# A change to a kernel

A Trainium2 kernel in Tile for eight cores. Each change is traced through the code before it is run; then its result is given, and at the end why.

## The inputs

From the reference program:

~~~python
kernel_name = 'mk_adj_resnorm_d4_adj_512_b93380'
~~~

The reference program's inputs, by name, type and shape, before any split over the cores:

~~~text
x: bfloat16 [2708, 512]
adj: bfloat16 [2708, 2708]
L0_gnn_W: bfloat16 [512, 512]
L0_gnn_b: bfloat16 [512]
L1_gnn_W_Q: bfloat16 [512, 512]
L1_gnn_W_K: bfloat16 [512, 512]
L1_gnn_W_V: bfloat16 [512, 512]
L2_gnn_Wq: bfloat16 [512, 512]
L2_gnn_bq: bfloat16 [512]
L2_gnn_Wk: bfloat16 [512, 512]
L2_gnn_bk: bfloat16 [512]
L2_gnn_Wv: bfloat16 [512, 512]
L2_gnn_bv: bfloat16 [512]
L3_gnn_W: bfloat16 [512, 512]
L3_gnn_b: bfloat16 [512]
~~~

## The kernel

This version passes the check below. Parts that the changes do not touch are left out, as marked.

~~~python
import math
from concourse import mybir
import concourse.bass as bass
from concourse.libnrt import PhysicalAddress
from concourse.masks import make_identity
from concourse.replica_groups import get_dma_mask_from_physical, logical_to_physical_core_id
F32 = mybir.dt.float32
BF = mybir.dt.bfloat16
HF = mybir.dt.float16
ALU = mybir.AluOpType
ACTF = mybir.ActivationFunctionType
AX = mybir.AxisListType
N = 2708
D = 512
R = 8
L = 339
W = (128, 128, 83)
O = (0, 128, 256)
T = 3
W2 = W[2]
W2L = N - (R - 1) * L - O[2]
REM = N - 2 * R * 128
KU = (R, R, -(-REM // 128))
KT = sum(KU)
KBASE = (0, R, 2 * R)
KL = REM - (KU[2] - 1) * 128
PAD = KT * 128 - N
CB = (0, R * 128, 2 * R * 128)
CW = (R * 128, R * 128, REM)
SL = D // R
ISQ = 1.0 / math.sqrt(D)
GROUPS = [list(range(8))]
MESH = ("core_a", "core_b", "hbm")
def input_shard_spec():
    return {
        "L0_gnn_W": (MESH, None),
        "L1_gnn_W_K": (MESH, None),
        "L2_gnn_Wk": (None, MESH),
        "L2_gnn_Wv": (MESH, None),
    }
def kernel(tc, ins, outs):
# ... lines 42 to 44 left out
    with (
# ... lines 46 to 48 left out
        tc.tile_pool(name="dram", bufs=1, space=bass.MemoryType.DRAM) as dram,
# ... lines 50 to 53 left out
    ):
        nc.scalar.preload_act_table_set("natural_log_exp_and_others")
        def load_w(key, name, tag, eng=nc.sync):
            pool, bufs = (big, 3) if tag == "PT" else (cst, 1)
            w = pool.tile([128, 4, D], BF, name=name, tag=tag, bufs=bufs)
            eng.dma_start(out=w[:], in_=ins[key].rearrange("(c p) d -> p c d", p=128))
            return w
        def load_s(eng, key, name):
            w = cst.tile([SL, D], BF, name=name)
            eng.dma_start(out=w[:], in_=ins[key][:, :])
            return w
        wks = load_s(nc.scalar, "L1_gnn_W_K", "wks")
        wq = load_w("L1_gnn_W_Q", "wq", "r0", nc.scalar)
        A = big.tile([128, T, N], BF, name="A")
# ... lines 68 to 74 left out
        X = [big.tile([128, KU[u], D], BF, name=f"X{u}", tag=f"V{u}") for u in range(T)]
        xr = x[0:R * L - L, :].rearrange("(r l) d -> l r d", l=L)
        def load_x(u, h):
            r0, r1 = (0, 4) if h == 0 else (4, 7)
            nc.sync.dma_start(out=X[u][:, r0:r1, :], in_=xr[O[u]:O[u] + 128, r0:r1, :])
            if h == 1:
                b = 7 * L + O[u]
                nc.sync.dma_start(out=X[u][:, 7, :], in_=x[b:b + 128, :])
        load_x(0, 0)
        nc.vector.memset(X[2][:, KU[2] - 1, :], 0.0)
        xl = big.tile([128, T, D], BF, name="xl")
        bb = cst.tile([128, 3, D], BF, name="bb")
        def behind(ap):
            gate = dram.tile([1, 1], F32, name="gate")
            nc.sync.dma_start(out=gate[:], in_=ap)
        def load_x2():
            for r in range(R):
                src, n, dst = r * L + O[2], (W2L if r == R - 1 else W2), r * W2
                while n:
                    k, p = divmod(dst, 128)
                    m = min(n, 128 - p)
                    nc.sync.dma_start(out=X[2][p:p + m, k, :], in_=x[src:src + m, :])
                    src, dst, n = src + m, dst + m, n - m
        def load_rest():
            nc.sync.dma_start(out=xl[:, 0:2, :], in_=x[bass.ds(row0, 256), :].rearrange("(t p) d -> p t d", p=128))
            nc.sync.dma_start(out=xl[0:W2L, 2, :], in_=x[bass.ds(row0 + O[2], W2L), :])
            nc.sync.dma_start(out=xl[W2L:W2, 2, :], in_=x[bass.ds(row4, W2 - W2L), :])
            for i, key in enumerate(("L0_gnn_b", "L2_gnn_bv", "L3_gnn_b")):
                nc.sync.dma_start(out=bb[:, i, :], in_=ins[key].rearrange("(o d) -> o d", o=1).to_broadcast([128, D]))
        idb = cst.tile([128, 128], BF, name="idb")
        make_identity(nc, idb[:])
        idh = cst.tile([128, 128], HF, name="idh")
        nc.gpsimd.tensor_copy(idh[:], idb[:])
        idf = cst.tile([128, 128], F32, name="idf")
        nc.gpsimd.tensor_copy(idf[:], idb[:])
        ones = cst.tile([1, 128], BF, name="ones")
        nc.vector.memset(ones[:], 1.0)
        onesf = cst.tile([1, 128], F32, name="onesf")
        nc.vector.memset(onesf[:], 1.0)
        eps = cst.tile([128, 2], F32, name="eps")
        nc.vector.memset(eps[:, 0:1], 1e-5)
        nc.vector.memset(eps[:, 1:2], 1e-8)
        w0t = cst.tile([128, 4, SL], BF, name="w0t")
        pack1 = cst.tile([128, 2 * SL + 1], F32, name="pack1")
        pack = cst.tile([128, 8, SL], BF, name="pack")
        dg = cst.tile([128, T, 2], F32, name="dg")
        nc.vector.memset(dg[:], 1.0)
        def spread(dst, src, pattern):
            with tc.collective(replica_groups=GROUPS, shared_outs=[dst], sems=1) as cc:
                inc = cc.remote_dma_broadcast_einops(dst, src, remote_sem=cc.sems[0], repeat=pattern)
                cc.wait_inc(cc.sems[0], inc, acquire=[dst])
        dve, act = nc.vector.tensor_copy, nc.scalar.copy
        Ar = big.tile([128, T, REM + PAD], BF, name="Ar")
        nc.vector.memset(Ar[:, :, REM:REM + PAD], 0.0)
        AT = big.tile([128, KT, L], BF, name="AT")
        SPLIT = 1000
        def degree(t):
            w = W[t]
            junk = wk.tile([128, N + PAD], BF, name="junk", tag="Pt")
            n = SPLIT if t == 2 else N
            nc.vector.tensor_scalar(out=junk[0:w, 0:n], in0=A[0:w, t, 0:n], scalar1=1.0, scalar2=0.0, op0=ALU.mult,
                                    op1=ALU.add, accum_out=dg[0:w, t, 0:1])
            if n < N:
                nc.scalar.activation(junk[0:w, n:N], A[0:w, t, n:N], ACTF.Copy, accum_out=dg[0:w, t, 1:2])
        def inv_sqrt_degree(t):
            if t == 2:
                nc.vector.tensor_tensor(out=dg[:, t, 0:1], in0=dg[:, t, 0:1], in1=dg[:, t, 1:2], op=ALU.add)
            nc.scalar.activation(lnd[:, t:t + 1], dg[:, t, 0:1], ACTF.Ln, bias=eps[:, 1:2])
            nc.scalar.activation(dis[:, t:t + 1], lnd[:, t:t + 1], ACTF.Exp, scale=-0.5)
        def pack_rest(t):
            w = W[t]
            nc.gpsimd.tensor_copy(Ar[0:w, t, 0:7 * W2].rearrange("p (r f) -> p r f", r=7),
                                  A[0:w, t, 0:7 * L].rearrange("p (r l) -> p r l", r=7)[:, :, O[2]:L])
            nc.gpsimd.tensor_copy(Ar[0:w, t, 7 * W2:REM], A[0:w, t, 7 * L + O[2]:N])
        def transpose_a(t, u, cp, pool=tpp):
            w = W[t]
            ps = pool.tile([128, R, 128], BF, name="tpA", tag={tpp: "tp", sp: "s", accp: "acc"}[pool])
            for j in range(KU[u]):
                src = A[0:w, t, j * L + O[u]:j * L + O[u] + 128] if u < 2 else Ar[0:w, t, j * 128:j * 128 + 128]
                nc.tensor.transpose(ps[:, j, 0:w], src, idb[0:w, 0:w])
            cp(AT[:, KBASE[u]:KBASE[u] + KU[u], O[t]:O[t] + w], ps[:, 0:KU[u], 0:w])
        def transpose_s(src, dst):
            ps = accp.tile([128, 4, SL], BF, name="tpS", tag="acc")
            for c in range(4):
                nc.tensor.transpose(ps[:, c, :], src[:, c * 128:(c + 1) * 128], idb[0:SL, 0:SL])
            nc.scalar.copy(dst, ps[:])
        wqt = big.tile([128, 4, D], BF, name="wqt", tag="PT", bufs=3)
        qs = cst.tile([128, 4], F32, name="qs")
        def transpose_q(c):
            ps = accp.tile([128, D], BF, name="tpW", tag="acc")
            for r in range(4):
                nc.tensor.transpose(ps[:, r * 128:(r + 1) * 128], wq[:, r, c * 128:(c + 1) * 128], idb[:])
            nc.scalar.activation(wqt[:, c, :], ps[:], ACTF.Copy, accum_out=qs[:, c:c + 1])
        dis = cst.tile([128, T], F32, name="dis")
        lnd = cst.tile([128, T], F32, name="lnd")
        disg = [cst.tile([128, R, 1], F32, name=f"disg{u}") for u in range(2)]
        disd = dram.tile([R, W2], F32, name="disd")
        disr = cst.tile([128, KU[2]], F32, name="disr")
        w0g = cst.tile([128, R, 4, SL], BF, name="w0g", tag="G2")
        wkt = cst.tile([128, 4, SL], BF, name="wkt")
        qb = wk.tile([128, 4, 128], BF, name="qb", tag="vl")
        g = {}
        def g1_mean():
            nc.gpsimd.tensor_scalar(out=qs[:], in0=qs[:], scalar1=-1.0 / D, scalar2=None, op0=ALU.mult)
            for c in range(4):
                nc.gpsimd.tensor_scalar(out=qb[:, c, :], in0=idb[:], scalar1=0.0, scalar2=qs[:, c:c + 1],
                                        op0=ALU.mult, op1=ALU.add)
        def g1_product():
            g["p"] = accp.tile([128, 4, SL], F32, name="gps", tag="acc")
            for m in range(4):
                for c in range(4):
                    nc.tensor.matmul(g["p"][:, m, :], lhsT=wqt[:, c, m * 128:(m + 1) * 128], rhs=wkt[:, c, :],
                                     start=(c == 0), stop=False)
                for c in range(4):
                    nc.tensor.matmul(g["p"][:, m, :], lhsT=qb[:, c, :], rhs=wkt[:, c, :], start=False, stop=(c == 3))
        def scale_x(k0, k1):
            for k in range(k0, k1):
                u = 0 if k < R else 1 if k < 2 * R else 2
                j, m = k - KBASE[u], KL if k == KT - 1 else 128
                s = disg[u][0:m, j, :] if u < 2 else disr[0:m, j:j + 1]
                nc.vector.tensor_scalar(out=X[u][0:m, j, :], in0=X[u][0:m, j, :], scalar1=s, scalar2=None,
                                        op0=ALU.mult)
        def xk(k, c):
            u = 0 if k < R else 1 if k < 2 * R else 2
            return X[u][:, k - KBASE[u], c * 128:(c + 1) * 128]
        with tc.collective(replica_groups=GROUPS, shared_outs=[disg[0][:], disg[1][:], disd[:]], sems=3) as cc:
            def send_dis(t):
                if t < 2:
                    return cc.remote_dma_broadcast_einops(disg[t][:], dis[:, t:t + 1], remote_sem=cc.sems[t],
                                                          repeat="R p f -> S p R f")
                return cc.remote_dma_broadcast_einops(disd[:], dis[0:W2, 2:3], remote_sem=cc.sems[2],
                                                      repeat="R p f -> S R (p f)")
# ... lines 207 to 242 left out
        def load_dis():
            nc.sync.dma_start(out=disr[:, 0:KU[2] - 1],
                                in_=dflat[0:(KU[2] - 1) * 128].rearrange("(k p) -> p k", p=128))
            nc.sync.dma_start(out=disr[0:KL, KU[2] - 1:KU[2]],
                                in_=dflat[(KU[2] - 1) * 128:REM].rearrange("(p k) -> p k", k=1))
        gm = cst.tile([128, 2], F32, name="gm")
        gx = cst.tile([1, 1], F32, name="gx")
        pack1g = cst.tile([128, R, 2 * SL + 1], F32, name="pack1g")
        def g1_absmax():
            nc.vector.tensor_reduce(out=gm[:, 0:1], in_=g["p"][:], op=ALU.max, axis=AX.XY, apply_absolute_value=True)
        def g1_max():
            g["m"] = accp.tile([128, 128], F32, name="mps", tag="acc")
            nc.tensor.matmul(g["m"][0:1, :], lhsT=gm[:, 0:1], rhs=idf[:], start=True, stop=True)
            nc.vector.tensor_reduce(out=gx[:], in_=g["m"][0:1, :], op=ALU.max, axis=AX.X)
            nc.vector.tensor_scalar(out=gx[:], in0=gx[:], scalar1=1e-30, scalar2=None, op0=ALU.max)
# ... lines 258 to 272 left out
        hps = [sp.tile([128, 256], F32, name="hps", tag="s") for c in range(4)]
        def hidden(k0, k1):
            for k in range(k0, k1):
                for c in range(4):
                    nc.tensor.matmul(hps[c][:], lhsT=xk(k, c), rhs=AT[:, k, 0:256],
                                     start=(k == 0), stop=(k == KT - 1))
# ... lines 279 to 287 left out
        wk2s = cst.tile([128, 4, SL], BF, name="wk2s")
        nc.sync.dma_start(out=wk2s[:], in_=ins["L2_gnn_Wk"].rearrange("(c p) s -> p c s", p=128))
        bq4 = cst.tile([4, 128], BF, name="bq4")
# ... lines 291 to 301 left out
        for t in range(T):
            r = wk.tile([128, D], F32, name="res")
            nc.vector.tensor_tensor(out=r[0:W[t], :], in0=xl[0:W[t], t, :], in1=bb[0:W[t], 0, :], op=ALU.add)
            res.append(r)
        h0 = big.tile([128, 4, L], BF, name="h0")
        for c in range(4):
            (dve, act)[c % 2](h0[:, c, 0:256], hps[c][:])
        G1 = cst.tile([128, 4, R, SL], HF, name="G1")
        smax = cst.tile([128, 2], F32, name="smax")
        ratio = cst.tile([128, R], F32, name="ratio")
        srs = pack1g[:, :, 2 * SL:2 * SL + 1]
        nc.vector.tensor_reduce(out=smax[:, 0:1], in_=srs, op=ALU.max, axis=AX.XY)
        sc1 = cst.tile([128, 1], F32, name="sc1")
        nsc1 = cst.tile([128, 1], F32, name="nsc1")
# ... lines 316 to 326 left out
        def layernorm(xp, t, odt, name, ebias=None, st=None):
            w = W[t]
            mv = wk.tile([128, 2], F32, name="mv")
            rs = wk.tile([128, 2], F32, name="rs")
            if st is None:
                st = wk.tile([128, 1, 6], F32, name="st")
                nc.vector.bn_stats(out=st[0:w, 0, :], in_=xp[0:w, :])
            nc.vector.bn_aggr(out=mv[0:w, :], in_=st[0:w, :, :].rearrange("p a b -> p (a b)"))
            nc.scalar.activation(rs[0:w, 0:1], mv[0:w, 1:2], ACTF.Ln,
                                 bias=eps[0:w, 0:1] if ebias is None else ebias)
            nc.scalar.activation(rs[0:w, 1:2], rs[0:w, 0:1], ACTF.Exp, scale=-0.5)
            def end():
                xn = wk.tile([128, D], odt, name=name, tag="x", bufs=6)
                nc.vector.tensor_scalar(out=xn[0:w, :], in0=xp[0:w, :], scalar1=mv[0:w, 0:1], scalar2=rs[0:w, 1:2],
                                        op0=ALU.subtract, op1=ALU.mult)
                return xn
            return end
        xs = {1: {}, 2: {}, 3: {}}
        hts = {1: {}, 2: {}, 3: {}}
        def transpose_x(layer, t):
            w = W[t]
            wp = w + w % 2
            ps = tpp.tile([128, 4, wp], HF, name="tpX", tag="tp")
            for c in range(4):
                nc.tensor.transpose(ps[:, c, 0:w], xs[layer][t][0:w, c * 128:(c + 1) * 128], idh[0:w, 0:w])
            ht = wk.tile([128, 4, w], HF, name="ht", tag=f"ht{t}", bufs=2)
            nc.scalar.copy(ht[:], ps[:, :, 0:w])
            hts[layer][t] = ht
        def project(ht, t, w):
            ps = sp.tile([128, D], F32, name="pj", tag="s")
            for c in range(4):
                nc.tensor.matmul(ps[0:W[t], :], lhsT=ht[:, c, :], rhs=w(c), start=(c == 0), stop=(c == 3))
            return ps
        Hs, Vs, tts, vls = {}, {}, {}, {}
        def send_h(layer, u):
            H = big.tile([128, R, 4, W[u]], HF, name=f"H{layer}{u}", tag=f"H{u}")
            Hs[layer, u] = H
            spread(H[:], hts[layer][u][:], "R p c f -> S p R c f")
        def send_v(layer, u):
            if layer not in Vs:
                Vs[layer] = [big.tile([128, KU[i], D], BF, name=f"V{layer}{i}", tag=f"{'H' if layer == 3 else 'V'}{i}")
                             for i in range(T)]
            V, vl = Vs[layer], vls[layer, u]
            if u < 2:
                spread(V[u][:], vl[:], "R p f -> S p R f")
                return
            nc.vector.memset(V[2][:, KU[2] - 1, :], 0.0)
            vd = dram.tile([R * W2, D], BF, name="vd")
            spread(vd[:], vl[0:W2, :], "R p f -> S (R p) f")
            n = (KU[2] - 1) * 128
            nc.sync.dma_start(out=V[2][:, 0:KU[2] - 1, :], in_=vd[0:n, :].rearrange("(k p) d -> p k d", p=128))
            nc.sync.dma_start(out=V[2][0:KL, KU[2] - 1, :], in_=vd[n:REM, :])
        G2 = cst.tile([128, 4, R, SL], BF, name="G2")
        crl = cst.tile([1, SL], F32, name="crl")
        crow = cst.tile([128, 4], F32, name="crow")
        crd = dram.tile([R, SL], F32, name="crd")
        packg = cst.tile([128, R, 8, SL], BF, name="packg")
        def left(layer, t):
            w, ht = W[t], hts[layer][t]
            ps = accp.tile([128, 4, w], F32, name="tt", tag="acc")
            for c in range(4):
                for k in range(4):
                    gk = (G1 if layer == 1 else G2)[:, k, 2 * c:2 * c + 2, :]
                    nc.tensor.matmul(ps[:, c, :], lhsT=gk, rhs=ht[:, k, :], start=(k == 0), stop=(k == 3))
            tt = wk.tile([128, 4, w], HF if layer == 1 else BF, name="tt", tag=f"tt{t}", bufs=1)
            if layer == 1:
                act(tt[:], ps[:])
            else:
                nc.vector.scalar_tensor_tensor(out=tt[:], in0=ps[:], scalar=ISQ / 2,
                                               in1=crow[:].unsqueeze(2).to_broadcast([128, 4, w]),
                                               op0=ALU.mult, op1=ALU.add)
            tts[layer, t] = tt
        def values(layer, t):
            w = W[t]
            ps = project(hts[layer][t], t, (lambda c: wv[:, c, :]) if layer == 1 else (lambda c: packg[:, :, c, :]))
            vl = wk.tile([128, D], BF, name="vl")
            if layer == 1:
                nc.scalar.copy(vl[0:w, :], ps[0:w, :])
            else:
                nc.vector.tensor_tensor(out=vl[0:w, :], in0=ps[0:w, :], in1=bb[0:w, 1, :], op=ALU.add)
            vls[layer, t] = vl
        def end0(t):
            w = W[t]
            ps = sp.tile([128, D], F32, name="y0", tag="s")
            for c in range(4):
                nc.tensor.matmul(ps[0:w, :], lhsT=h0[:, c, O[t]:O[t] + w], rhs=w0g[:, :, c, :],
                                 start=(c == 0), stop=(c == 3))
            xp = wk.tile([128, D], F32, name="xp", bufs=2)
            nc.vector.scalar_tensor_tensor(out=xp[0:w, :], in0=ps[0:w, :], scalar=dis[0:w, t:t + 1],
                                           in1=res[t][0:w, :], op0=ALU.mult, op1=ALU.add)
            return xp
        hp2 = accp.tile([128, 4, W2], F32, name="hp2", tag="acc")
        def hidden2(c):
            for k in range(KT):
                nc.tensor.matmul(hp2[:, c, :], lhsT=xk(k, c), rhs=AT[:, k, O[2]:L],
                                 start=(k == 0), stop=(k == KT - 1))
# ... lines 423 to 430 left out
        send_h(1, 0)
        xs[1][1] = layernorm(xp1, 1, HF, "x1")()
        hidden2(3)
        act(h0[:, :, O[2]:L], hp2[:])
        left(1, 0)
        transpose_x(1, 1)
        send_h(1, 1)
        xp2 = end0(2)
        cnt = cst.tile([128, T], F32, name="cnt")
        deg1 = cst.tile([128, T], F32, name="deg1")
        dege = cst.tile([128, T], F32, name="dege")
        cnt2 = cst.tile([128, T, 2], F32, name="cnt2")
        nc.vector.memset(cnt2[:], 1.0)
        db = big.tile([128, T, D], BF, name="db", tag="xl")
        crs = {}
        def count(t):
            w = W[t]
            for h in range(2):
                junk = big.tile([128, N // 2], BF, name="S", bufs=3)
                nc.vector.tensor_scalar(out=junk[0:w, :], in0=A[0:w, t, h * N // 2:(h + 1) * N // 2], scalar1=0.0,
                                        scalar2=0.0, op0=ALU.not_equal, op1=ALU.add, accum_out=cnt2[0:w, t, h:h + 1])
        def count_end():
            nc.vector.tensor_tensor(out=cnt[:], in0=cnt2[:, :, 0], in1=cnt2[:, :, 1], op=ALU.add)
            nc.vector.tensor_scalar(out=cnt[:], in0=cnt[:], scalar1=1.0, scalar2=None, op0=ALU.max)
            nc.vector.tensor_scalar(out=deg1[:], in0=cnt[:], scalar1=1.0, scalar2=None, op0=ALU.add)
            nc.vector.tensor_tensor(out=dege[:], in0=cnt[:], in1=cnt[:], op=ALU.mult)
            nc.vector.tensor_scalar(out=dege[:], in0=dege[:], scalar1=1e-5, scalar2=None, op0=ALU.mult)
            for t in range(T):
                nc.vector.tensor_scalar(out=db[:, t, :], in0=bb[:, 2, :], scalar1=cnt[:, t:t + 1], scalar2=None,
                                        op0=ALU.mult)
        class Attention:
            def __init__(self, layer, groups):
                self.layer, self.groups = layer, groups
                self.Pt = [wk.tile([128, N + PAD], BF, name="Pt") for t in range(T)]
                for p in self.Pt:
                    nc.vector.memset(p[:, N:N + PAD], 0.0)
                self.mx = [wk.tile([128, 6], F32, name="mx") for t in range(T)]
                self.nm = [wk.tile([128, T], F32, name="nm") for t in range(T)]
                self.sm = [wk.tile([128, T], F32, name="sm") for t in range(T)]
                self.fs = [wk.tile([128, T], F32, name="f") for t in range(T)]
                self.rss = [wk.tile([128, 5], F32, name="ss") for t in range(T)]
                self.PT = {}
            def scores(self, i, t):
                layer, w, u = self.layer, W[t], self.groups[i]
                H, Pt, mx, nm, sm, fs = Hs[layer, u], self.Pt[t], self.mx[t], self.nm[t], self.sm[t], self.fs[t]
                S = big.tile([128, R * 128], F32, name="S", bufs=3)
                for g in range(2):
                    ps = sp.tile([128, 4, W[u]], F32, name="sps", tag="s")
                    for c in range(4):
                        nc.tensor.matmul(ps[0:w, :, :], lhsT=tts[layer, t][:, c, :], rhs=H[:, 4 * g:4 * g + 4, c, :],
                                         start=(c == 0), stop=(c == 3))
                    if u < 2:
                        src = ps[0:w, :, :]
                        if g == 0:
                            av = A[0:w, t, 0:4 * L].rearrange("p (r l) -> p r l", r=4)[:, :, O[u]:O[u] + 128]
                        else:
                            av = A[0:w, t, O[u] + 4 * L - 211:O[u] + 4 * L - 211 + 4 * L].rearrange(
                                "p (r l) -> p r l", r=4)[:, :, 211:L]
                        sv = S[0:w, g * 512:g * 512 + 512].rearrange("p (r f) -> p r f", r=4)
                    else:
                        c0 = g * 4 * W2
                        c1 = min(c0 + 4 * W2, REM)
                        src = ps[0:w, :, :].rearrange("p r f -> p (r f)")[:, 0:c1 - c0]
                        av = Ar[0:w, t, c0:c1]
                        sv = S[0:w, c0:c1]
                    nc.vector.tensor_tensor_reduce(
                        out=sv, in0=src, in1=av, scale=1.0 if layer == 1 else 2.0, scalar=-3.0e38,
                        op0=ALU.mult if layer == 1 else ALU.add, op1=ALU.max,
                        accum_out=mx[0:w, 2 * i + g:2 * i + g + 1])
                nu = nm[0:w, i:i + 1]
                neg = wk.tile([128, 6], F32, name="neg")
                nc.vector.tensor_scalar(out=neg[0:w, 0:2 * i + 2], in0=mx[0:w, 0:2 * i + 2],
                                        scalar1=nsc1[0:w, :] if layer == 1 else -1.0, scalar2=3.0e38, op0=ALU.mult,
                                        op1=ALU.min, accum_out=nu)
                if i == T - 1:
                    nc.scalar.activation(fs[0:w, :], nm[0:w, :], ACTF.Exp, bias=nu, scale=-1.0)
                nc.scalar.activation(Pt[0:w, CB[u]:CB[u] + CW[u]], S[0:w, 0:CW[u]], ACTF.Exp, bias=nu,
                                     scale=sc1[0:w, :] if layer == 1 else 1.0, accum_out=sm[0:w, i:i + 1])
            def total(self, t):
                w, ss = W[t], self.rss[t]
                nc.vector.tensor_tensor_reduce(out=ss[0:w, 0:T], in0=self.sm[t][0:w, :], in1=self.fs[t][0:w, :],
                                               scale=1.0, scalar=0.0, op0=ALU.mult, op1=ALU.add,
                                               accum_out=ss[0:w, 3:4])
                nc.vector.reciprocal(ss[0:w, 4:5], ss[0:w, 3:4])
                nc.vector.tensor_scalar(out=ss[0:w, 0:T], in0=self.fs[t][0:w, :], scalar1=ss[0:w, 4:5], scalar2=None,
                                        op0=ALU.mult)
            def transpose_p(self, t, i, cp):
                w, u = W[t], self.groups[i]
                if i == 0:
                    self.PT[t] = big.tile([128, KT, w], BF, name="PT", bufs=3)
                PT = self.PT[t]
                ps = tpp.tile([128, R, w + w % 2], BF, name="tpP", tag="tp")
                for j in range(KU[u]):
                    k = KBASE[u] + j
                    nc.tensor.transpose(ps[:, j, 0:w], self.Pt[t][0:w, k * 128:k * 128 + 128], idb[0:w, 0:w])
                cp(PT[:, KBASE[u]:KBASE[u] + KU[u], :], ps[:, 0:KU[u], 0:w])
            def add(self, xp, ps, t, i):
                w = W[t]
                nc.vector.scalar_tensor_tensor(out=xp[0:w, :], in0=ps, scalar=self.rss[t][0:w, i:i + 1],
                                               in1=(xs[self.layer][t] if i == 0 else xp)[0:w, :], op0=ALU.mult,
                                               op1=ALU.add)
            def apply(self, t, hooks, pool=(accp, "acc")):
                w, V = W[t], Vs[self.layer]
                xp = wk.tile([128, D], F32, name="xp", bufs=2)
                k = 0
                for i, u in enumerate(self.groups):
                    pv = pool[0].tile([128, D], F32, name="pv", tag=pool[1])
                    for j in range(KU[u]):
                        nc.tensor.matmul(pv[0:w, :], lhsT=self.PT[t][:, KBASE[u] + j, :], rhs=V[u][:, j, :],
                                         start=(j == 0), stop=(j == KU[u] - 1))
                        for hook in hooks.get(k, ()):
                            hook()
                        k += 1
                    self.add(xp, pv[0:w, :], t, i)
                return xp
            def apply_short(self, t, hooks, pool=(accp, "acc")):
                w, V = W[t], Vs[self.layer]
                xp = wk.tile([128, D], F32, name="xp", bufs=2)
                k, obs = 0, []
                def back(i):
                    ps = tpp.tile([128, 4, 128], BF, name="tpO", tag="tp")
                    for c in range(4):
                        nc.tensor.transpose(ps[0:w, c, :], obs[i][:, c, :], idb[:])
                    self.add(xp, ps[0:w, :, :].rearrange("p c f -> p (c f)"), t, i)
                for i, u in enumerate(self.groups):
                    pv = pool[0].tile([128, 4, w], F32, name="pvt", tag=pool[1])
                    for c in range(4):
                        for j in range(KU[u]):
                            nc.tensor.matmul(pv[:, c, :], lhsT=V[u][:, j, c * 128:(c + 1) * 128],
                                             rhs=self.PT[t][:, KBASE[u] + j, :], start=(j == 0), stop=(j == KU[u] - 1))
                    ob = wk.tile([128, 4, w], BF, name="ob", tag="ob", bufs=2)
                    act(ob[:], pv[:])
                    obs.append(ob)
                    for _ in range(KU[u]):
                        for hook in hooks.get(k, ()):
                            hook()
                        k += 1
                    if i:
                        back(i - 1)
                return lambda: (back(T - 1), xp)[1]
            def norm(self, xp, t):
                xs[self.layer + 1][t] = layernorm(xp, t, HF, f"x{self.layer + 1}")()
            def finish(self, tiles, after):
                tp, nl = self.transpose_p, self.layer + 1
                a, b, c = tiles
                self.scores(1, a)
                self.scores(2, a)
                self.scores(1, b)
                tp(a, 0, dve)
                self.scores(2, b)
                tp(a, 1, act)
                self.scores(1, c)
                tp(a, 2, dve)
                self.total(a)
                self.scores(2, c)
                tp(b, 0, dve)
                late = {}
                free = (sp, "s")
                def run(t, hooks, *pool):
                    if t == 2:
                        end = self.apply_short(t, hooks, *pool)
                        late[0] = lambda: layernorm(end(), t, HF, f"x{nl}")
                    else:
                        xp = self.apply(t, hooks, *pool)
                        xs[nl][t] = layernorm(xp, t, HF, f"x{nl}")()
                def next_rows(t, n):
                    first, last = (14, 17) if t != 2 else (15, 18)
                    hooks = {first: [lambda: transpose_x(nl, t)], last: [lambda: after(t)]}
                    if t == 2:
                        def begin():
                            late[1] = late[0]()
                        def end():
                            xs[nl][t] = late[1]()
                        hooks[2], hooks[6] = [begin], [end]
                    return hooks
                def merge(*ds):
                    return {k: [f for d in ds for f in d.get(k, ())] for d in ds for k in d}
                run(a, {2: [lambda: tp(b, 1, act)], 7: [lambda: tp(b, 2, act), lambda: self.total(b)],
                        12: [lambda: tp(c, 0, act)], 17: [lambda: tp(c, 1, act)]})
                run(b, merge(next_rows(a, 0), {4: [lambda: tp(c, 2, act), lambda: self.total(c)]}), free)
                return self.apply(c, next_rows(b, 1), free)
        values(1, 0)
        norm2 = layernorm(xp2, 2, HF, "x1")
        left(1, 1)
        xs[1][2] = norm2()
        count(0)
        count(1)
# ... lines 618 to 620 left out
        bqp = tpp.tile([128, 4], BF, name="bqp", tag="tp")
        nc.tensor.transpose(bqp[:], bq4[:], idb[0:4, 0:4])
        bqt = cst.tile([128, 4], BF, name="bqt")
        act(bqt[:], bqp[:])
        transpose_s(wvs, pack[:, 0:4, :])
        g2 = sp.tile([128, 4, SL], F32, name="g2", tag="s")
        for m in range(4):
            for c in range(4):
                nc.tensor.matmul(g2[:, m, :], lhsT=w2q[:, c, m * 128:(m + 1) * 128], rhs=wk2s[:, c, :],
                                 start=(c == 0), stop=(c == 3))
        act(pack[:, 4:8, :], g2[:])
        crp = accp.tile([128, SL], F32, name="crp", tag="acc")
        for c in range(4):
            nc.tensor.matmul(crp[0:1, :], lhsT=bqt[:, c:c + 1], rhs=wk2s[:, c, :], start=(c == 0), stop=(c == 3))
        nc.scalar.mul(crl[:], crp[0:1, :], ISQ / 2)
        at = Attention(1, (0, 1, 2))
        at.scores(0, 0)
        count(2)
        left(1, 2)
        values(1, 2)
        for u in range(T):
            send_v(1, u)
        spread(packg[:], pack[:], "R p c f -> S p R c f")
        nc.gpsimd.tensor_copy(G2[:], packg[:, :, 4:8, :].rearrange("p r c f -> p c r f"))
        spread(crd[:], crl[:], "R p f -> S R (p f)")
        nc.sync.dma_start(out=crow[:], in_=crd[:, :].rearrange("r f -> (r f)").rearrange("(c p) -> p c", p=128))
        at.scores(0, 1)
        at.scores(0, 2)
        count_end()
        w3 = load_w("L3_gnn_W", "w3", "r0")
        xp1 = at.finish((0, 2, 1), lambda t: send_h(2, t))
        norm1 = layernorm(xp1, 1, HF, "x2")
        left(2, 0)
        xs[2][1] = norm1()
        values(2, 0)
        left(2, 2)
        transpose_x(2, 1)
        send_h(2, 1)
        values(2, 2)
        at = Attention(2, (0, 2, 1))
        at.scores(0, 0)
        at.scores(0, 2)
        left(2, 1)
        values(2, 1)
        for u in (0, 2, 1):
            send_v(2, u)
        at.scores(0, 1)
        dxs = {}
        def begin3(t):
            w = W[t]
            ps = project(hts[3][t], t, lambda c: w3[:, c, :])
            vl = wk.tile([128, D], BF, name="vl")
            act(vl[0:w, :], ps[0:w, :])
            vls[3, t] = vl
            cr = wk.tile([128, D], BF, name="cr")
            if w < 128:
                nc.vector.memset(cr[:], 0.0)
            nc.vector.scalar_tensor_tensor(out=cr[0:w, :], in0=ps[0:w, :], scalar=deg1[0:w, t:t + 1],
                                           in1=db[0:w, t, :], op0=ALU.mult, op1=ALU.add)
            crs[t] = cr
            dx = wk.tile([128, D], F32, name="dx", tag="res")
            nc.scalar.activation(dx[0:w, :], xs[3][t][0:w, :], ACTF.Copy, scale=cnt[0:w, t:t + 1])
            dxs[t] = dx
            send_v(3, t)
        def begin3_last(t):
            cr = wk.tile([128, D], BF, name="cr")
            vl = wk.tile([128, D], BF, name="vl")
            dx = wk.tile([128, D], F32, name="dx", tag="res")
            V, d = Vs[3][t], [slice(0, 256), slice(256, 512)]
            ps = [accp.tile([128, 256], F32, name="pj", tag="acc") for h in range(2)]
            for h in range(2):
                for c in range(4):
                    nc.tensor.matmul(ps[h][:], lhsT=hts[3][t][:, c, :], rhs=w3[:, c, d[h]], start=(c == 0), stop=(c == 3))
                act(vl[:, d[h]], ps[h][:])
            with tc.collective(replica_groups=GROUPS, shared_outs=[V[:]], sems=2) as cc:
                for h in range(2):
# ... lines 697 to 705 left out
        avs = [[sp.tile([128, 256], F32, name="av", tag="s") for h in range(2)] for t in range(2)]
        order = (2, 0, 1)
        def pool3(u, t, hooks={}):
            for j in range(KU[u]):
                for h in range(2):
                    nc.tensor.matmul(avs[t][h][:], lhsT=AT[:, KBASE[u] + j, O[t]:O[t] + 128],
                                     rhs=Vs[3][u][:, j, h * 256:h * 256 + 256],
                                     start=(u == order[0] and j == 0), stop=False)
                if j in hooks:
                    hooks[j]()
        def pool3_last(u, t, h):
            d = slice(h * 256, h * 256 + 256)
            nc.tensor.matmul(avs[t][h][:], lhsT=idb[:], rhs=crs[t][:, d], start=False, stop=False)
            for j in range(KU[u]):
                nc.tensor.matmul(avs[t][h][:], lhsT=AT[:, KBASE[u] + j, O[t]:O[t] + 128], rhs=Vs[3][u][:, j, d],
                                 start=False, stop=(j == KU[u] - 1))
        Og = [big.tile([W[u], R, D], BF, name=f"O{u}", tag=f"V{u}") for u in range(T)]
# ... lines 723 to 728 left out
        def short3(us, c):
            d = slice(c * 128, c * 128 + 128)
            pts[c] = accp.tile([128, W2], F32, name="avt", tag="acc")
            if us[0] == order[0]:
                nc.tensor.matmul(pts[c][:], lhsT=crs[2][:, d], rhs=idb[:, 0:W2], start=True, stop=False)
            for u in us:
                for j in range(KU[u]):
                    nc.tensor.matmul(pts[c][:], lhsT=Vs[3][u][:, j, d], rhs=AT[:, KBASE[u] + j, O[2]:L],
                                     start=False, stop=(u == order[-1] and j == KU[u] - 1))
        orr = out[0:(R - 1) * L, :].rearrange("(r l) d -> l r d", l=L)
        os = {}
        with tc.collective(replica_groups=GROUPS, shared_outs=[o[:] for o in Og], sems=T) as cc:
            back = [tpp.tile([128, 2, 128], BF, name="tpO", tag="tp") for h in range(2)]
            ob = wk.tile([128, 4, W2], BF, name="ob", tag="ob", bufs=2)
            sth = [wk.tile([128, 2, 6], F32, name="sth") for t in range(T)]
            xps = {}
            def last3(c):
                short3(order, c)
                nc.scalar.activation(ob[:, c, :], pts[c][:], ACTF.Relu)
            def turn(c):
                nc.tensor.transpose(back[c // 2][0:W2, c % 2, :], ob[:, c, :], idb[:])
            def half(t, h):
                d, w = slice(h * 256, h * 256 + 256), W[t]
                if not h:
                    xps[t] = wk.tile([128, D], F32, name="xp", bufs=2)
                if t < 2:
                    nc.vector.scalar_tensor_tensor(out=xps[t][:, d], in0=avs[t][h][:], scalar=0.0, in1=dxs[t][:, d],
                                                   op0=ALU.max, op1=ALU.add)
                else:
                    nc.vector.tensor_tensor(out=xps[t][0:w, d], in0=back[h][0:w, :, :].rearrange("p c f -> p (c f)"),
                                            in1=dxs[t][0:w, d], op=ALU.add)
                nc.vector.bn_stats(out=sth[t][0:w, h, :], in_=xps[t][0:w, d])
            def norm3(t):
                return layernorm(xps[t], t, BF, "xo", dege[0:W[t], t:t + 1], sth[t])
# ... lines 763 to 785 left out
            for arm in tc.SwitchCoreId([mybir.EngineType.Pool]):
                rank = arm.logical % R
                def core(r):
                    return logical_to_physical_core_id(arm.logical - rank + r, arm.node_id_4)
                to = PhysicalAddress.from_phys(core(0), node_id=arm.node_id_4)
                if not rank:
                    cc.wait_entry_barrier(synchronizes=[o[:] for o in Og])
                for t in range(T):
                    if rank:
                        cc.remote_dma(Og[t][:, rank, :], os[t][0:W[t], :], remote_sem=cc.sems[t], pid=to.pnc,
                                      routing_id=to.rid, dma_engine_mask=get_dma_mask_from_physical(arm.pa.phys, to.phys))
                    else:
                        total = sum(get_dma_mask_from_physical(core(r), to.phys).bit_count() for r in range(1, R))
                        cc.wait_inc(cc.sems[t], total, acquire=[Og[t][:]])
        with tc.If(pid == 0):
            def store_own(t):
                nc.sync.dma_start(out=out[O[t]:O[t] + W[t], :], in_=os[t][0:W[t], :])
            def store_others(t):
                if t < 2:
                    b = O[t] + 128
                    rows = out[b:b + (R - 1) * L, :].rearrange("(r l) d -> l r d", l=L)[L - 128:L, :, :]
                    nc.sync.dma_start(out=rows, in_=Og[t][:, 1:R, :])
                    return
                nc.sync.dma_start(out=orr[O[t]:O[t] + W[t], 1:R - 1, :], in_=Og[t][:, 1:R - 1, :])
                base = (R - 1) * L + O[t]
                nc.sync.dma_start(out=out[base:base + W2L, :], in_=Og[t][0:W2L, R - 1, :])
            store_own(0)
            store_own(1)
            store_others(0)
            store_own(2)
            store_others(1)
            store_others(2)
~~~

## The check

Each version is built for the chip and then run in the instruction-level simulator with its race detector on. The run must end, and the outputs must be finite and agree with the reference within bounds. A version can fail by a data race, a semaphore race, a deadlock, NaN or inf, wrong values, a read of memory that it has not written, or a refusal by the build. The simulator fills memory that was never written with NaN and refuses most reads of bytes that still belong to an earlier tile. Tile gives a tile its slot at its first write; tiles of one tag take their slots in the order in which the code first writes them, while other ready work may be reordered; a deadlock over slots is found when the kernel is built. The race detector takes semaphore waits and drains, with what follows from them, as order. Queue order serves between TensorE's matmuls and transposes, except in the row-tile case below; on another engine it does not order a compute instruction's write after an earlier compute instruction's read, whatever the distance. It also counts as data races, when nothing orders them, two engines on one PSUM bank and 32-partition quadrant, reads included; two matmuls from different row tiles of one tiling mode into one bank and quadrant; and two Pool instructions in which different Q7 cores both read or both write the same 16 partitions, the cores being counted from each operand's start partition. A wait on an engine's compute instruction covers its earlier compute instructions. Most reads of SBUF or PSUM bytes last written under another tensor's name are refused, padding included.

## Change 1, to the kernel above

~~~diff
--- before.py
+++ after.py
@@ -130,7 +130,7 @@
         SPLIT = 1000
         def degree(t):
             w = W[t]
-            junk = wk.tile([128, N + PAD], BF, name="junk", tag="Pt")
+            junk = wk.tile([128, N + PAD], BF, name="junk", tag="Pt", bufs=2)
             n = SPLIT if t == 2 else N
             nc.vector.tensor_scalar(out=junk[0:w, 0:n], in0=A[0:w, t, 0:n], scalar1=1.0, scalar2=0.0, op0=ALU.mult,
                                     op1=ALU.add, accum_out=dg[0:w, t, 0:1])
@@ -359,9 +359,14 @@
             return ps
         Hs, Vs, tts, vls = {}, {}, {}, {}
         def send_h(layer, u):
-            H = big.tile([128, R, 4, W[u]], HF, name=f"H{layer}{u}", tag=f"H{u}")
-            Hs[layer, u] = H
-            spread(H[:], hts[layer][u][:], "R p c f -> S p R c f")
+            if u < 2:
+                H = big.tile([128, R, 4, W[u]], HF, name=f"H{layer}{u}", tag=f"H{u}")
+                spread(H[:], hts[layer][u][:], "R p c f -> S p R c f")
+                Hs[layer, u] = H[:].rearrange("p r c f -> p c r f")
+            else:
+                H = big.tile([128, 4, R, W2], HF, name=f"H{layer}{u}", tag=f"H{u}")
+                spread(H[:], hts[layer][u][:], "R p c f -> S p c R f")
+                Hs[layer, u] = H[:]
         def send_v(layer, u):
             if layer not in Vs:
                 Vs[layer] = [big.tile([128, KU[i], D], BF, name=f"V{layer}{i}", tag=f"{'H' if layer == 3 else 'V'}{i}")
@@ -458,18 +463,67 @@
             for t in range(T):
                 nc.vector.tensor_scalar(out=db[:, t, :], in0=bb[:, 2, :], scalar1=cnt[:, t:t + 1], scalar2=None,
                                         op0=ALU.mult)
+        peak = cst.tile([128, T, W2], F32, name="peak")
+        peakb = cst.tile([128, 128], BF, name="peakb")
+        nc.vector.memset(peakb[:], 0.0)
+        peakr = cst.tile([128, 1], F32, name="peakr")
+        peakd = cst.tile([128, W2], BF, name="peakd")
+        onesb = cst.tile([128, 128], BF, name="onesb")
+        nc.vector.memset(onesb[:], 1.0)
+        onesl = cst.tile([128, 1], BF, name="onesl")
+        nc.vector.memset(onesl[:], 0.0)
+        nc.vector.memset(onesl[0:KL, :], 1.0)
         class Attention:
             def __init__(self, layer, groups):
                 self.layer, self.groups = layer, groups
-                self.Pt = [wk.tile([128, N + PAD], BF, name="Pt") for t in range(T)]
+                self.Pt = [wk.tile([128, N + PAD], BF, name="Pt", bufs=2) for t in range(2)]
                 for p in self.Pt:
                     nc.vector.memset(p[:, N:N + PAD], 0.0)
-                self.mx = [wk.tile([128, 6], F32, name="mx") for t in range(T)]
-                self.nm = [wk.tile([128, T], F32, name="nm") for t in range(T)]
-                self.sm = [wk.tile([128, T], F32, name="sm") for t in range(T)]
-                self.fs = [wk.tile([128, T], F32, name="f") for t in range(T)]
+                self.mx = [wk.tile([128, 6], F32, name="mx") for t in range(2)]
+                self.nm = [wk.tile([128, T], F32, name="nm") for t in range(2)]
+                self.sm = [wk.tile([128, T], F32, name="sm") for t in range(2)]
+                self.fs = [wk.tile([128, T], F32, name="f") for t in range(2)]
                 self.rss = [wk.tile([128, 5], F32, name="ss") for t in range(T)]
-                self.PT = {}
+                self.PT = {2: big.tile([128, KT, W2], BF, name="PT", bufs=3)}
+                self.ST = big.tile([128, KT, W2], F32, name="ST")
+                nc.vector.memset(self.ST[:, KT - 1, :], -1.0e30)
+            def scores_short(self, i):
+                layer, u, tt, ST = self.layer, self.groups[i], tts[self.layer, 2], self.ST
+                H = Hs[layer, u].rearrange("p c r f -> p c (r f)") if u == 2 else Hs[layer, u]
+                op = ALU.mult if layer == 1 else ALU.add
+                for k0, k1 in ((0, 4), (4, KU[u])):
+                    ps = sp.tile([128, 4, W2], F32, name="spt", tag="s")
+                    for k in range(k0, k1):
+                        m = KL if KBASE[u] + k == KT - 1 else 128
+                        for c in range(4):
+                            nodes = H[:, c, k, :] if u < 2 else H[:, c, k * 128:k * 128 + m]
+                            nc.tensor.matmul(ps[0:m, k - k0, :], lhsT=nodes, rhs=tt[:, c, :], start=(c == 0),
+                                             stop=(c == 3))
+                    a, b = KBASE[u] + k0, KBASE[u] + k1
+                    if b == KT:
+                        b -= 1
+                        nc.vector.tensor_tensor(out=ST[0:KL, b, :], in0=ps[0:KL, k1 - 1 - k0, :],
+                                                in1=AT[0:KL, b, O[2]:L], op=op)
+                    nc.vector.tensor_tensor(out=ST[:, a:b, :], in0=ps[:, 0:b - a, :], in1=AT[:, a:b, O[2]:L], op=op)
+                nc.vector.tensor_reduce(out=peak[:, i, :], in_=ST[:, KBASE[u]:KBASE[u] + KU[u], :].rearrange("p k f -> p f k"),
+                                        op=ALU.max, axis=AX.X)
+                if i:
+                    nc.vector.tensor_tensor(out=peakb[:, 0:W2] if i == T - 1 else peak[:, i, :], in0=peak[:, i, :],
+                                            in1=peak[:, i - 1, :], op=ALU.max)
+            def peak_rows(self):
+                ps = accp.tile([128, 128], BF, name="pkt", tag="acc")
+                nc.tensor.transpose(ps[:], peakb[:], idb[:])
+                nc.vector.tensor_reduce(out=peakr[:], in_=ps[:], op=ALU.max, axis=AX.X)
+                nc.vector.tensor_scalar(out=peakd[:], in0=idb[:, 0:W2], scalar1=peakr[:], scalar2=None, op0=ALU.mult)
+            def exp_short(self):
+                ps = accp.tile([128, W2], F32, name="pkb", tag="acc")
+                nc.tensor.matmul(ps[:], lhsT=onesb[:], rhs=peakd[:], start=True, stop=True)
+                for u in self.groups:
+                    part = self.ST[:, KBASE[u]:KBASE[u] + KU[u], :]
+                    nc.vector.tensor_tensor(out=part, in0=part, in1=ps[:].unsqueeze(1).to_broadcast([128, KU[u], W2]),
+                                            op=ALU.subtract)
+                    nc.scalar.activation(self.PT[2][:, KBASE[u]:KBASE[u] + KU[u], :], part, ACTF.Exp,
+                                         scale=sc1[:] if self.layer == 1 else 2.0)
             def scores(self, i, t):
                 layer, w, u = self.layer, W[t], self.groups[i]
                 H, Pt, mx, nm, sm, fs = Hs[layer, u], self.Pt[t], self.mx[t], self.nm[t], self.sm[t], self.fs[t]
@@ -477,7 +531,7 @@
                 for g in range(2):
                     ps = sp.tile([128, 4, W[u]], F32, name="sps", tag="s")
                     for c in range(4):
-                        nc.tensor.matmul(ps[0:w, :, :], lhsT=tts[layer, t][:, c, :], rhs=H[:, 4 * g:4 * g + 4, c, :],
+                        nc.tensor.matmul(ps[0:w, :, :], lhsT=tts[layer, t][:, c, :], rhs=H[:, c, 4 * g:4 * g + 4, :],
                                          start=(c == 0), stop=(c == 3))
                     if u < 2:
                         src = ps[0:w, :, :]
@@ -544,46 +598,50 @@
                     self.add(xp, pv[0:w, :], t, i)
                 return xp
             def apply_short(self, t, hooks, pool=(accp, "acc")):
-                w, V = W[t], Vs[self.layer]
-                xp = wk.tile([128, D], F32, name="xp", bufs=2)
-                k, obs = 0, []
-                def back(i):
+                w, V, PT = W[t], Vs[self.layer], self.PT[t]
+                ks = [(u, j) for u in self.groups for j in range(KU[u])]
+                done = 0
+                pv = pool[0].tile([128, 4, w], F32, name="pvt", tag=pool[1])
+                for c in range(4):
+                    for n, (u, j) in enumerate(ks):
+                        nc.tensor.matmul(pv[:, c, :], lhsT=V[u][:, j, c * 128:(c + 1) * 128], rhs=PT[:, KBASE[u] + j, :],
+                                         start=(n == 0), stop=(n == KT - 1))
+                    while done < KT * (c + 1) // 4:
+                        for hook in hooks.get(done, ()):
+                            hook()
+                        done += 1
+                sums = tpp.tile([128, 1], F32, name="sums", tag="tp")
+                for k in range(KT):
+                    nc.tensor.matmul(sums[0:w, :], lhsT=PT[:, k, :], rhs=onesl[:] if k == KT - 1 else onesb[:, 0:1], start=(k == 0), stop=(k == KT - 1))
+                ob = wk.tile([128, 4, w], BF, name="ob", tag="ob", bufs=2)
+                act(ob[:], pv[:])
+                nc.vector.reciprocal(self.rss[t][0:w, 0:1], sums[0:w, :])
+                def end():
+                    xp = wk.tile([128, D], F32, name="xp", bufs=2)
                     ps = tpp.tile([128, 4, 128], BF, name="tpO", tag="tp")
                     for c in range(4):
-                        nc.tensor.transpose(ps[0:w, c, :], obs[i][:, c, :], idb[:])
-                    self.add(xp, ps[0:w, :, :].rearrange("p c f -> p (c f)"), t, i)
-                for i, u in enumerate(self.groups):
-                    pv = pool[0].tile([128, 4, w], F32, name="pvt", tag=pool[1])
-                    for c in range(4):
-                        for j in range(KU[u]):
-                            nc.tensor.matmul(pv[:, c, :], lhsT=V[u][:, j, c * 128:(c + 1) * 128],
-                                             rhs=self.PT[t][:, KBASE[u] + j, :], start=(j == 0), stop=(j == KU[u] - 1))
-                    ob = wk.tile([128, 4, w], BF, name="ob", tag="ob", bufs=2)
-                    act(ob[:], pv[:])
-                    obs.append(ob)
-                    for _ in range(KU[u]):
-                        for hook in hooks.get(k, ()):
-                            hook()
-                        k += 1
-                    if i:
-                        back(i - 1)
-                return lambda: (back(T - 1), xp)[1]
+                        nc.tensor.transpose(ps[0:w, c, :], ob[:, c, :], idb[:])
+                    self.add(xp, ps[0:w, :, :].rearrange("p c f -> p (c f)"), t, 0)
+                    return xp
+                return end
             def norm(self, xp, t):
                 xs[self.layer + 1][t] = layernorm(xp, t, HF, f"x{self.layer + 1}")()
             def finish(self, tiles, after):
                 tp, nl = self.transpose_p, self.layer + 1
+                self.scores_short(1)
+                self.scores_short(2)
+                self.scores(1, 0)
+                self.peak_rows()
+                self.scores(2, 0)
+                self.exp_short()
+                tp(0, 0, dve)
+                self.scores(1, 1)
+                tp(0, 1, act)
+                tp(0, 2, dve)
+                self.total(0)
+                self.scores(2, 1)
+                tp(1, 0, dve)
                 a, b, c = tiles
-                self.scores(1, a)
-                self.scores(2, a)
-                self.scores(1, b)
-                tp(a, 0, dve)
-                self.scores(2, b)
-                tp(a, 1, act)
-                self.scores(1, c)
-                tp(a, 2, dve)
-                self.total(a)
-                self.scores(2, c)
-                tp(b, 0, dve)
                 late = {}
                 free = (sp, "s")
                 def run(t, hooks, *pool):
@@ -593,7 +651,7 @@
                     else:
                         xp = self.apply(t, hooks, *pool)
                         xs[nl][t] = layernorm(xp, t, HF, f"x{nl}")()
-                def next_rows(t, n):
+                def next_rows(t):
                     first, last = (14, 17) if t != 2 else (15, 18)
                     hooks = {first: [lambda: transpose_x(nl, t)], last: [lambda: after(t)]}
                     if t == 2:
@@ -603,12 +661,9 @@
                             xs[nl][t] = late[1]()
                         hooks[2], hooks[6] = [begin], [end]
                     return hooks
-                def merge(*ds):
-                    return {k: [f for d in ds for f in d.get(k, ())] for d in ds for k in d}
-                run(a, {2: [lambda: tp(b, 1, act)], 7: [lambda: tp(b, 2, act), lambda: self.total(b)],
-                        12: [lambda: tp(c, 0, act)], 17: [lambda: tp(c, 1, act)]})
-                run(b, merge(next_rows(a, 0), {4: [lambda: tp(c, 2, act), lambda: self.total(c)]}), free)
-                return self.apply(c, next_rows(b, 1), free)
+                run(a, {2: [lambda: tp(1, 1, act)], 12: [lambda: tp(1, 2, act), lambda: self.total(1)]})
+                run(b, next_rows(a), free)
+                return self.apply(c, next_rows(b), free)
         values(1, 0)
         norm2 = layernorm(xp2, 2, HF, "x1")
         left(1, 1)
@@ -645,7 +700,7 @@
         spread(crd[:], crl[:], "R p f -> S R (p f)")
         nc.sync.dma_start(out=crow[:], in_=crd[:, :].rearrange("r f -> (r f)").rearrange("(c p) -> p c", p=128))
         at.scores(0, 1)
-        at.scores(0, 2)
+        at.scores_short(0)
         count_end()
         w3 = load_w("L3_gnn_W", "w3", "r0")
         xp1 = at.finish((0, 2, 1), lambda t: send_h(2, t))
@@ -659,7 +714,7 @@
         values(2, 2)
         at = Attention(2, (0, 2, 1))
         at.scores(0, 0)
-        at.scores(0, 2)
+        at.scores_short(0)
         left(2, 1)
         values(2, 1)
         for u in (0, 2, 1):
@@ -812,6 +867,6 @@
             store_own(0)
             store_own(1)
             store_others(0)
+            store_others(1)
             store_own(2)
-            store_others(1)
             store_others(2)
~~~

### Trace

1. The diff, hunk by hunk.
 - `degree`: `junk` now asks for `bufs=2` on tag `Pt`.
 - `send_h`: for u<2 the same tile, stored as a permuted view. For u=2 the tile is `[128, 4, R, W2]`, filled by "R p c f -> S p c R f".
 - New constants: `peak`, `peakb`, `peakr`, `peakd`, `onesb`, `onesl`.
 - `Attention.__init__`: two row tiles keep `Pt`, `mx`, `nm`, `sm`, `fs`. `PT[2]` is created early, and `ST` is new.
 - New `scores_short`, `peak_rows`, `exp_short`: node-major scores for tile 2. They use tags `s` and `acc`.
 - `scores`: `H` indexed `[:, c, 4g:4g+4, :]`.
 - `apply_short`: one chain over 22 blocks, sums by matmul in tag `tp`.
 - `finish`: new order and hooks. Callers use `scores_short(0)`.
 - Tail: `store_others(1)` moves before `store_own(2)`.

2. Constants: REM = 660, KU = (8, 8, 6), KT = 22, KL = 20, PAD = 108, W2 = 83, W2L = 79.

3. `send_h`. Does the u=2 view name the right nodes? The flattened column r*83+f runs to 663, and `scores_short` uses 0..659. `Ar` packs seven runs of 83 and then 79, so column 7*83+78 = 659 is the last in both. Rank r's destination is p, c, f with runs of 83 HF elements, and no element is named twice. Partitions stay in dim 0. For u<2 the view yields the same p, r, f operand that `scores` had. This closes.

4. `scores_short`, u=0, chunk (0,4). `ps` is 4*83*4 = 1328 bytes, inside one bank. Each k closes its four-step group before the next k's `start`, so the bit clearing harms no open sum: the Trainium skill's PSUM page says `first_mm` clears bits and leaves data. Operands are `[128,128]` stationary and `[128,83]` moving, both in SBUF. Output goes to rows 0..127. The middle trip, u=1 chunk (4,8), writes ST blocks 12..15. The last, u=2 chunk (4,6): a=20, b=22, block k=5 uses columns 640:660, m=20. Then b=21, and `ps[0:20, 1, :]` with `AT[0:20, 21, ...]` goes to ST rows 0..19. Block 20 is written from `ps[:, 0:1, :]`. No unwritten PSUM row is read.

5. Are ST rows 20..127 of block 21 written? `nc.vector.memset(self.ST[:, KT - 1, :], -1.0e30)` covers them in each instance, and Tile orders the later partial write. `AT` columns 256..338 are full for every block, since `Ar` padding is zeroed and transposed too.

6. Peak. `tensor_reduce` fills `peak[:, i, :]`. At i=1 the maximum with slot 0 lands in slot 1; at i=2 it lands in `peakb[:, 0:83]`. Columns 83..127 were zeroed. Every partition has 21 finite blocks, so no -1e30 wins. The BF transpose output is a BF tile, as a transpose needs. `peakr` is fp32; `peakd` is diagonal, with rows 83..127 zero because `idb[:, 0:W2]` is zero there. `onesb` times `peakd` puts peak f on all 128 partitions.

7. Does rounding `peakb` to bf16 spoil the softmax? The same shift serves every node of a row, so it cancels in the division. It could only let an exponent rise slightly above zero: about 2^-9 of the scaled peak. Padding gives exp of a huge negative number, which is 0.

8. Scale. Layer 1: product times A, then `sc1`, as `scores` does. Layer 2: `scores` takes (src + av)*2 and Exp with scale 1; here the sum is unscaled and Exp has 2.0. Equal. `sc1[:]` on 128 partitions has its writer in lines left out, but `scores` already reads `sc1[0:128]` for tile 0.

9. `exp_short` operands: one PSUM input, broadcast along a free dim, and an SBUF fp32 output; legal for VectorE. ScalarE reads ST and writes PT after it, which Tile orders by semaphore.

10. `apply_short`. Hooks fire for `done` up to 5, 11, 16 and 22 after c = 0..3, so keys 14 and 17 run once each, after c=2 and c=3, between complete groups. `sums` adds 22 products; the last uses `onesl`, with 20 ones, and PT is zero in the other rows anyway. `reciprocal` goes to `rss[2]` column 0, and `add(..., 0)` reads exactly that with `xs[layer][2]`. V padding rows are zeroed by the memset in `send_v`.

11. `finish` with (0, 2, 1). `tp(1,0)` precedes `run(a)`; hooks 2 and 12 do `tp(1,1)`, `tp(1,2)` and `total(1)`, before `apply(1)`. `scores(0,0)` and `scores(0,1)` are called outside, and i=1, 2 inside. Layer 2 needs `tts[2,2]`: `left(2, 2)` stands before `scores_short(0)`, and the H for u=2 is sent by the hook at 18 of layer 1's `apply(c)`. The second call's tile order is in lines left out.

12. Slots. Could two `Pt` slots deadlock? Layer 1's last `Pt[1]` read is `tp(1,2)` in `run(a)`; layer 2's memsets come after `finish`. The `degree` junk tiles have no later reader shown. `PT` has three slots: `PT[2]` first written in `exp_short`, then 0, then 1; layer 2's reuse follows layer 1's reads in code order. `ST` of layer 2 waits on layer 1's Exp only. Tag `xp`: `end()` writes at hook 2 and is consumed at hook 6, while `apply(c)` first writes its own after k=7. No cycle is visible.

13. PSUM slots: in the call with (0, 2, 1) `pvt` is one `s` slot out of at least four (`hps` holds four at once); `sums` and `tpO` are short-lived in `tp`; `pkt` and `pkb` are freed by their readers. Nothing is held waiting on a later tile.

14. Space. New bytes are 7304 for ST plus about 1.8 KB of constants. One `Pt` slot, 5632 bytes, goes if the pool default was three. Net about 3.4 KB. Pool defaults and several tiles are in lines left out, so the total cannot be formed; a refusal stays possible.

15. Tail. `store_others(1)` writes rows 467..594 plus multiples of 339; `store_own(2)` writes 256..338. Disjoint, and `Og[1]` was acquired and `os[2]` written before.

16. Weighing. No certain fault follows. The riskiest new access is the Exp and sum over block 21's padding rows, closed by the -1e30 memset and `onesl`. Residual risk is SBUF space and the unseen second `finish` call. The forecast is a pass.

Verdict before the run: it passes the check (chance of passing: 77 in 100).

### Result

The version passed the check.

## Why change 1 passed

A near version produced NaN or inf:

~~~text
concourse.bass_interp.WorkerFailure: Worker process crashed during simulation: 1 (exit code 1), 2 (exit code 1), 3 (exit code 1), 4 (exit code 1), 5 (exit code 1), 6 (exit code 1), 7 (exit code 1), 8 (exit code 1)
Worker 1 raised bass_rust.NonfiniteError: dt.float32@ST_1524_set+1328:[[1826, 128], [1, 498]]_scaled_and_biased has 8964 nonfinite elements, 14.0625%
(The other workers' errors are in this exception's `raised`, and on stderr.)
~~~

From that version to this one:

~~~diff
--- before.py
+++ after.py
@@ -471,4 +471,7 @@
         onesb = cst.tile([128, 128], BF, name="onesb")
         nc.vector.memset(onesb[:], 1.0)
+        onesl = cst.tile([128, 1], BF, name="onesl")
+        nc.vector.memset(onesl[:], 0.0)
+        nc.vector.memset(onesl[0:KL, :], 1.0)
         class Attention:
             def __init__(self, layer, groups):
@@ -484,5 +487,5 @@
                 self.PT = {2: big.tile([128, KT, W2], BF, name="PT", bufs=3)}
                 self.ST = big.tile([128, KT, W2], F32, name="ST")
-                nc.vector.memset(self.ST[:, KT - 1, :], -3.0e38)
+                nc.vector.memset(self.ST[:, KT - 1, :], -1.0e30)
             def scores_short(self, i):
                 layer, u, tt, ST = self.layer, self.groups[i], tts[self.layer, 2], self.ST
@@ -610,5 +613,5 @@
                 sums = tpp.tile([128, 1], F32, name="sums", tag="tp")
                 for k in range(KT):
-                    nc.tensor.matmul(sums[0:w, :], lhsT=PT[:, k, :], rhs=onesb[:, 0:1], start=(k == 0), stop=(k == KT - 1))
+                    nc.tensor.matmul(sums[0:w, :], lhsT=PT[:, k, :], rhs=onesl[:] if k == KT - 1 else onesb[:, 0:1], start=(k == 0), stop=(k == KT - 1))
                 ob = wk.tile([128, 4, w], BF, name="ob", tag="ob", bufs=2)
                 act(ob[:], pv[:])
~~~

The likeliest break was block 21 of `ST`, where only rows 0..19 hold real nodes (`KL` = 20). Rows 20..127 keep the memset value through `exp_short`: the peak is subtracted, then Exp applies `scale=sc1[:] if self.layer == 1 else 2.0`. The fill must therefore stay finite after scaling as well as before it.

The near version filled with -3.0e38. Its message names `ST` at offset 1328 = 16*83, with rows of 1826 = 22*83 and a length of 498 = 6*83: the u=2 part. The 8964 nonfinite elements are 108*83, which is rows 20..127 of one block, and 8964 of 128*498 = 63744 is 14.0625%. The suffix `_scaled_and_biased` puts the overflow after the scale. -3.0e38 times 2.0 is -6.0e38, beyond fp32's about -3.4e38; `sc1` above about 1.13 would do the same in layer 1. Which layer it was, the message does not say.

`nc.vector.memset(self.ST[:, KT - 1, :], -1.0e30)` gives -2.0e30 in layer 2, finite, and its Exp is 0. The rule comes from the message and the code: the simulator refuses a nonfinite scaled Exp input. The `onesl` column keeps padding out of `sums`, but it did not cure this message.

On a chip. No chip run of this version is shown, and a pass in the simulator leaves that open.

The trace in hindsight. Step 16 decided it, naming the Exp over block 21's padding and the -1e30 memset, with steps 5 and 7 behind it. Step 7 left out the product with the scale, which is what separates the two fills. Step 7's figure of 2^-9 is too small: bf16 keeps 8 significant bits, so rounding to nearest can be off by up to 2^-8 of the peak; the shift still cancels, so its conclusion stands. Steps 8, 11, 12 and 14 rested partly on left-out lines: the writer of `sc1`, the second `finish` call, earlier users of the tags, the space total. Step 15 also leans on unseen lines for what fills `os`. The pass settles, for this build and simulator, the doubts on space, slot deadlock and that second call.

To carry over. When a masking fill passes through a subtraction and an Exp with a scale, multiply the fill by the largest scale and check that the product stays within fp32, as well as that its Exp is 0.
